# A change to a kernel

A Trainium2 kernel in raw Bass. Each change is traced through the code before it is run; then its result is given, and at the end why.

## The inputs

The reference program's inputs, by name, type and shape:

~~~text
x: float32 [64, 32, 512]
itok_Bx16_0_63: int32 [64, 16]
itok_B_207_1644: int32 [64]
itok_B_0_7: int32 [64]
itok_B_0_23: int32 [64]
itok_B_4_50: int32 [64]
L0_cond_Wq: float32 [4096, 512]
L0_cond_Wk: float32 [1024, 512]
L0_cond_Wv: float32 [1024, 512]
L0_cond_Wo: float32 [512, 4096]
L0_cond_q_norm_w: float32 [128]
L0_cond_k_norm_w: float32 [128]
L0_cond_k_cache: float32 [64, 32, 8, 128]
L0_cond_v_cache: float32 [64, 32, 8, 128]
L1_cond_W: float32 [512, 512]
L1_cond_Wr: float32 [8, 512]
L1_cond_A: float32 [8, 16, 512]
L1_cond_B: float32 [8, 512, 16]
L2_cond_W: float32 [512, 512]
L2_cond_b: float32 [512]
L2_cond_lora_As: float32 [32, 512, 16]
L2_cond_lora_Bs: float32 [32, 16, 512]
L3_cond_A: float32 [64, 512, 16]
L3_cond_B: float32 [64, 16, 512]
~~~

## The kernel

This version passes the check below. Parts that the changes do not touch are left out, as marked.

~~~python
from contextlib import ExitStack
import numpy as np
import concourse.bass as bass
from concourse import mybir
from concourse.alu_op_type import AluOpType as ALU
ACT = mybir.ActivationFunctionType
AX = mybir.AxisListType
F32 = mybir.dt.float32
F32R = mybir.dt.float32r
I32 = mybir.dt.int32
U32 = mybir.dt.uint32
P = 128
B, S, D = 64, 32, 512
DC = D // P
TOK = B * S
TB = P // S
NT = TOK // P
HQ, HK, HD = 32, 8, 128
REP = HQ // HK
NPP, PSIZE, PAGES = 16, 32, 64
L = NPP * PSIZE
KEYS = L + S
KC = L // P
ROWS = REP * S
QUARTER = 4
SLICE = 512
NQ, NK, NV = HQ * HD // SLICE, HK * HD // SLICE, HK * HD // SLICE
NSL = NQ + NK + NV
HS = SLICE // HD
SLOTS = NPP + 2
O_BYTES = 2 * HK * ROWS * 4
WO_EARLY = 24
HI_EARLY = 20
SPLIT_FROM = 6
HALF = HD // 2
SCALE = float(HD) ** -0.5
RMS_EPS = 1e-6
NEG = -1e30
E, R1 = 8, 16
LANG_BIAS = 5.0
MOE_SCALING = 2.0
R2, LORA_SCALING = 16, 2.0
R3 = 16
ER = E * R1
LOWS = TB * R2
CH = 8
NCH = HQ // CH
TWO_PI = 6.283185307179586
TWO_PI_HI, TWO_PI_LO = 6.28125, 0.0019353071795864769
ROUND = 12582912.0
PI_IN = 3.1415925
def at_least(engine, sem, value):
    if not (isinstance(value, int) and value <= 0):
        engine.wait_ge(sem, value)
def o_start(nc):
    return (nc.sbuf_usable_end - O_BYTES) // 32 * 32
def hi_start(nc):
    return o_start(nc) - HI_EARLY * D * 4
def decoder(nc, x_t, x_rows, w_qkv, wo_t, q_norm_w, k_norm_w, inv_freq, k_pages, v_rows, block_table, seqlens,
            lang, slot2, slot3, w1_t, wr_a_t, b1_rows, w2_t, bias2, a2_rows, b2_rows, b3_rows, a3_rows, out):
    with ExitStack() as whole:
        def sem(name):
            return whole.enter_context(nc.semaphore(name))
        ident = whole.enter_context(nc.sbuf_tensor("ident", [P, P], F32))
        wo_start = nc.sbuf_base
        wo_early = whole.enter_context(nc.sbuf_tensor("wo_early", [P, WO_EARLY, D], F32))
# ... lines 67 to 71 left out
        q_dram = nc.dram_tensor("q_spill", (B, HD, HQ * S), F32, kind="Internal").ap()
        k_dram = nc.dram_tensor("k_spill", (B, HD, HK * S), F32, kind="Internal").ap()
        v_dram = nc.dram_tensor("v_spill", (TOK, HK * HD), F32, kind="Internal").ap()
        o_dram = nc.dram_tensor("o_spill", (B, HD, HQ * S), F32, kind="Internal").ap()
        with nc.Block() as block, ExitStack() as ctx:
            def sb(name, shape, dt=F32):
                return ctx.enter_context(nc.sbuf_tensor(name, shape, dt))
            q_start = nc.sbuf_base
            q_t = sb("q_t", [P, 2, HK, ROWS])
            k_start = nc.sbuf_base
            k_t = sb("k_t", [P, 2, SLOTS, HK, PSIZE])
# ... lines 83 to 94 left out
            def load_keys(sp, b, par):
                sp.dma_start(k_t[:, par, NPP].rearrange("p g n -> p (g n)"),
                             k_dram[bass.ds(b, 1)].rearrange("b d n -> (b d) n")).then_inc(qk_in[par], 16)
                _, page = nc.values_load_multi_w_load_instructions(
                    pages[0:1, bass.ds(b * NPP, NPP)], engines=[mybir.EngineType.SP], min_val=0,
                    max_val=PAGES - 1, skip_runtime_bounds_check_because="the table names pages of the cache")
                for i in range(NPP):
                    sp.dma_start(k_t[:, par, i].rearrange("p g n -> p (g n)"),
                                 k_pages[bass.ds(page[i], 1)].rearrange("b d n -> (b d) n")).then_inc(qk_in[par], 16)
            def load_queries(sp, b, par):
                sp.dma_start(q_t[:, par].rearrange("p g n -> p (g n)"),
                             q_dram[bass.ds(b, 1)].rearrange("b d n -> (b d) n")).then_inc(qk_in[par], 16)
            def name_values(b, par):
                nc.gpsimd.tensor_add(v_row[:, par], page_row[:, bass.ds(b * KC, KC)],
                                     in_page_i[:, :].broadcast_to([P, KC])).then_inc(v_named, 1)
            def gather_values(pool, par, c):
                pool.indirect_dma_start(
                    out=v_c[:, par, c], out_offset=None, in_=v_rows[:, :],
                    in_offset=bass.IndirectOffsetOnAxis(ap=v_row[:, par, c:c + 1], axis=0)).then_inc(v_in[par], 16)
            raw = nc.alloc_sbuf_tensor_at("raw", [P, 2, TB * CH * S], F32, offset=q_start)
            place = [k_start]
            def after(name, shape, halves=""):
                at, n = place[0], int(np.prod(shape[1:])) * 4
                place[0] = at + n
                whole_one = nc.alloc_sbuf_tensor_at(name, shape, F32, offset=at)
                return (whole_one, nc.alloc_sbuf_tensor_at(halves, shape, F32R, offset=at)) if halves else whole_one
# ... lines 121 to 139 left out
            def load_chunk(sp, t, c):
                src = o_dram[bass.ds(t * TB, TB), :, c * CH * S:(c + 1) * CH * S]
                sp.dma_start(raw[:, c % 2].rearrange("p (b n) -> p b n", b=TB), src.rearrange("b d n -> d b n"))\
                    .then_inc(raw_in[c], 16)
            def split_upper(act, t, c):
                act.wait_ge(raw_in[c], 16 * t + 16)
                nc.scalar.activation(o_hi[:, c % 2].rearrange("p h (b s) -> p b h s", s=S),
                                     raw[:, c % 2].rearrange("p (b h s) -> p b h s", b=TB, s=S), ACT.Copy)\
                    .then_inc(o_hi_done, 1)
            def split_lower(dve, t, c):
                dve.wait_ge(o_hi_done, t * NCH + c + 1)
                nc.vector.tensor_tensor(o_lo[:, c % 2].rearrange("p h (b s) -> p b h s", s=S),
                                        raw[:, c % 2].rearrange("p (b h s) -> p b h s", b=TB, s=S),
                                        o_hi[:, c % 2].bitcast(F32).rearrange("p h (b s) -> p b h s", s=S),
                                        ALU.subtract).then_inc(o_split, 1)
            def load_x(sp, t):
                sp.dma_start(x1[:, :], x_rows[bass.ds(t * P, P), :]).then_inc(x_rows_in, 16)
            def load_first(sp):
                load_x(sp, 0)
                sp.dma_start(wr_a[:, :, :], wr_a_t).then_inc(w_small_in, 16)
                sp.dma_start(b1[:, :], b1_rows).then_inc(w_small_in, 16)
            def load_late(sp):
                sp.dma_start(wo_late[:, :, :], wo_t[:, WO_EARLY:HQ, :]).then_inc(wo_in, 16)
            def load_weights(sp, w2):
                sp.dma_start(w1[:, :, :], w1_t).then_inc(w_small_in, 16)
                sp.dma_start(w2[:, :, :], w2_t).then_inc(w_small_in, 16)
                sp.dma_start(bias[:, :], bias2.partition_broadcast(P)).then_inc(w_small_in, 16)
            stored = [sem("stored0"), sem("stored1")]
            loads = (load_keys, load_queries, name_values, gather_values)
            projected, copied = project(nc, block, sem, ident, *tables, q_t, k_t, v_c, v_named, wo_early, wo_start, stored, loads, x_t, w_qkv, q_norm_w, k_norm_w,
                    inv_freq, block_table, seqlens, q_dram, k_dram, v_dram)
            own_summed, o_out = attend(nc, block, sem, projected, copied, ident, *tables, q_t, k_t, v_c, qk_in, v_in, v_named, wo_early, wo_in, lo_early, hi_early,
                   hi_early_done, early_split, stored, o_stored, loads, load_chunk, load_first, load_late, split_upper, split_lower, wo_t,
                   v_dram, o_dram)
            ctx.close()
            buffers = (raw, wo_late, lo_late, w1, w1_lo, o_hi, o_lo, o_split, wr_a, b1, b1_lo, bias, x1, up2, up2_lo, down2)
            finish(nc, block, sem, own_summed, o_out, ident, wo_early, wo_in, lo_early, hi_early, early_split, o_stored, buffers, q_start, early_bytes,
                   raw_in, x_rows_in, w_small_in, load_chunk, load_x, load_weights, split_upper, split_lower, lang, slot2, slot3, a2_rows, b2_rows, b3_rows, a3_rows, out)
def project(nc, block, sem, ident, seq_f, pages, page_row, in_page_i, key_index, q_t, k_t, v_c, v_named, wo_early, wo_start, stored, loads,
            x_t, w_qkv, q_norm_w, k_norm_w, inv_freq, block_table, seqlens, q_dram, k_dram, v_dram):
    MM_BANKS = 4
    ORDER = [NQ + NK, *range(NQ + NK), *range(NQ + NK + 1, NSL)]
    KIND = ["q" if i < NQ else "k" if i < NQ + NK else "v" for i in ORDER]
    TILES = NSL * NT
    GROUPS = NT // QUARTER
    QKS = (NQ + NK) * NT
    assert KIND[0] == KIND[-1] == "v" and "v" not in KIND[1:-1]
    with ExitStack() as ctx:
        def sb(name, shape, dt=F32):
            return ctx.enter_context(nc.sbuf_tensor(name, shape, dt))
        def part(buffer, start, shape, dt=F32):
            names = " ".join(f"d{i}" for i in range(len(shape) - 1))
            sizes = {f"d{i}": n for i, n in enumerate(shape[1:])}
            n = int(np.prod(shape[1:]))
            ap = buffer[:, start:start + n]
            ap = ap if dt == F32 else ap.bitcast(dt)
            return ap.rearrange(f"p ({names}) -> p {names}", **sizes)
        TRIG = NT * HALF
        k_halves = [k_t[:, i].rearrange("p s g n -> p (s g n)") for i in range(2)]
        v_flat = v_c[:, :, :, :].rearrange("p i c n -> p (i c n)")
        wo_flat = wo_early[:, :, :].rearrange("p h n -> p (h n)")
        X_RAW = 2 * DC * QUARTER * P
        x_raw = part(k_halves[0], 0, [P, 2, DC, QUARTER * P])
        freq = part(k_halves[0], X_RAW, [P, HALF])
        seq_i = part(k_halves[0], X_RAW + HALF, [P, B], I32)
        pos = part(k_halves[0], X_RAW + HALF + B, [P, NT])
        in_page = part(k_halves[0], X_RAW + HALF + B + NT, [P, 1])
        smalls = X_RAW + HALF + B + NT + 1
        eps = part(k_halves[0], smalls, [P, 1])
        sumsq, rms, rstd = (part(k_halves[0], smalls + 1 + i * 2 * HS, [P, 2, HS]) for i in range(3))
        w_raw = part(k_halves[1], 0, [P, 2, DC, SLICE])
        part_s = part(k_halves[1], 2 * DC * SLICE, [P, HS, HD])
        norm_q = part(k_halves[0], smalls + 1 + 6 * HS, [P, HD])
        norm_k = part(k_halves[0], smalls + 1 + 6 * HS + HD, [P, HD])
        tabs = [part(v_flat, i * NT * HD, [P, NT, HD]) for i in range(4)]
        straight, crossed = {"q": tabs[0], "k": tabs[1]}, {"q": tabs[2], "k": tabs[3]}
        part_c = part(q_t[:, 0].rearrange("p g n -> p (g n)"), 0, [P, 2, HS, HD])
        roped = part(q_t[:, 1].rearrange("p g n -> p (g n)"), 0, [P, 2, HS, HD])
        x_hi = nc.alloc_sbuf_tensor_at("x_hi", [P, DC, TOK], F32R, offset=wo_start)
        stage = part(wo_flat, DC * TOK, [P, 2, QUARTER * SLICE])
        x_lo = sb("x_lo", [P, DC, TOK], F32R)
        w_hi = sb("w_hi", [P, 2, DC, SLICE], F32R)
        w_lo = sb("w_lo", [P, 2, DC, SLICE], F32R)
        minus_norm = sb("minus_norm", [P, 2, HALF])
        squares = sb("squares", [P, 2, HS, HD])
        normed = sb("normed", [P, 2, HS, HD])
        angle, turns = (buf[:, :, :, :].rearrange("p i h d -> p (i h d)").rearrange("p (t n) -> p t n", n=HALF)
                        for buf in (squares, normed))
        reduced = part(q_t[:, 0].rearrange("p g n -> p (g n)"), 0, [P, NT, HALF])
        key_i = part(q_t[:, 1].rearrange("p g n -> p (g n)"), 0, [P, L], I32)
        cos, sin = straight["k"][:, :, HALF:HD], crossed["k"][:, :, HALF:HD]
        acc = [ctx.enter_context(nc.psum_tensor(f"acc{i}", [P, SLICE], F32)) for i in range(MM_BANKS)]
        flip = [ctx.enter_context(nc.psum_tensor(f"flip{i}", [P, SLICE], F32)) for i in range(2)]
        load_keys, load_queries, name_values, gather_values = loads
        PIECES = [(0, 1), (1, 2)] + [(t, t + 2) for t in range(2, NT, 2)]
        X_DONE = [sum(hi <= QUARTER * (q + 1) for _, hi in PIECES) for q in range(NT // QUARTER)]
        LATE = {1: 4, 3: 5, 5: 6, 7: 7, 9: 8}
        SINES_AT = (8, 10)
        def piece(k):
            lo, hi = PIECES[k]
            q = lo // QUARTER
            return slice(lo * P, hi * P), q, slice((lo - q * QUARTER) * P, (hi - q * QUARTER) * P)
        angles_in, consts_in = sem("angles_in"), sem("consts_in")
        x_first = sem("x_first")
        w_first = [sem(f"w_first{c}") for c in range(DC)]
# ... lines 245 to 267 left out
        roped_done = sem("roped_done")
        flipped = sem("flipped")
        staged_qk = sem("staged_qk")
        staged_v = sem("staged_v")
        def kind(n):
            return KIND[n // NT] if 0 <= n < TILES else None
        def is_qk(n):
            return kind(n) in ("q", "k")
        def qk_before(n):
            return min(max(n - NT, 0), QKS)
        def v_before(n):
            return min(n, NT) + max(n - NT - QKS, 0)
        def group_of(n):
            return n // QUARTER
        def w_landed(engine, s):
            engine.wait_ge(w_in[s % 2], 16 * (s // 2 + s % 2))
        def split_wait(engine, s):
            if s == 0:
                engine.wait_ge(first_split, DC)
            else:
                engine.wait_ge(w_split, DC * s)
        def acc_of(n):
            return acc[n % MM_BANKS]
        @block.sync
        def _(sp):
# ... lines 293 to 307 left out
            def first_batch(par):
                if par == 0:
                    for i in range(2):
                        sp.wait_ge(stored[i], 16 * (NSL - 1) * GROUPS // 2)
                    sp.wait_ge(x_split, len(PIECES))
                    sp.wait_ge(flipped, QKS)
                    sp.wait_ge(tables_k, 4)
                    split_wait(sp, NSL - 1)
                load_keys(sp, par, par)
                load_queries(sp, par, par)
            def follow_weights(s):
                if s + 2 < NSL:
                    split_wait(sp, s)
                    sp.dma_start(w_raw[:, s % 2], w_qkv[ORDER[s + 2]]).then_inc(w_in[s % 2], 16)
            def store(s, g):
# ... lines 323 to 330 left out
                else:
                    sp.wait_ge(staged_qk, qk_before(last))
                    to, at = (q_dram, i * HS * S) if KIND[s] == "q" else (k_dram, (i - NQ) * HS * S)
                    dst = to[g * QUARTER * TB:(g + 1) * QUARTER * TB, :, at:at + HS * S]
                    sp.dma_start(dst.rearrange("b d n -> d b n"),
                                 buf.rearrange("p (b n) -> p b n", n=HS * S)).then_inc(stored[g % 2], 16)
            for s in range(NSL):
                follow_weights(s)
                for g in range(GROUPS):
                    store(s, g)
                    if s == NSL - 1 and g < 2:
                        first_batch(g)
        @block.gpsimd
        def _(pool):
            nc.gpsimd.memset(ident[:, :], 0.0).then_inc(ident_done, 1)
            pool.wait_ge(ident_done, 1)
            nc.gpsimd.affine_select(out=ident[:, :], in_=ident[:, :], compare_op=ALU.not_equal, fill=1.0,
                                    base=0, pattern=[[-1, P]], channel_multiplier=1).then_inc(ident_done, 1)
            pool.wait_ge(ident_done, 2)
# ... lines 350 to 359 left out
            def split(s, c):
                par = s % 2
                if c == 0:
                    w_landed(pool, s)
                    at_least(pool, mm_done, NT * (s - 1))
                nc.gpsimd.tensor_copy(w_hi[:, par, c], w_raw[:, par, c]).then_inc(w_hi_done, 1)
                pool.wait_ge(w_hi_done, DC * s + c + 1)
                nc.gpsimd.tensor_sub(w_lo[:, par, c], w_raw[:, par, c], w_hi[:, par, c].bitcast(F32))\
                    .then_inc(w_split, 1)
            def table(to, trig, w, done):
                nc.gpsimd.tensor_mul(to, trig[:, :, :], w.unsqueeze(1).broadcast_to([P, NT, HALF])).then_inc(done, 1)
            def key_table(k):
                if k == 1:
                    pool.wait_ge(straight_q_done, 2)
                if k % 2:
                    pool.wait_ge(tables_k, k)
                to, trig, w = ((straight["k"][:, :, 0:HALF], cos, norm_k[:, 0:HALF]),
                               (cos, cos, norm_k[:, HALF:HD]),
                               (crossed["k"][:, :, 0:HALF], sin, minus_norm[:, 1]),
                               (sin, sin, norm_k[:, 0:HALF]))[k]
                table(to, trig, w, tables_k)
# ... lines 381 to 390 left out
            def cross(n):
                m, i, t = qk_before(n), n % 2, n % NT
                if m == (NQ * NT):
                    pool.wait_ge(tables_k, 4)
                pool.wait_ge(drained, m + 1)
                at_least(pool, roped_done, m - 1)
                cr = crossed[kind(n)]
                for lo, hi in ((0, HALF), (HALF, 0)):
                    last = nc.gpsimd.tensor_mul(
                        part_c[:, i, :, lo:lo + HALF], normed[:, i, :, hi:hi + HALF],
                        cr[:, t, lo:lo + HALF].unsqueeze(1).broadcast_to([P, HS, HALF]))
                last.then_inc(crossed_done, 1)
            for n in range(NT, TILES + 2):
                s, t = n // NT + 1, n % NT
                if is_qk(n - 2):
                    cross(n - 2)
                if t in (3, 6, 9, 12) and s < NSL:
                    split(s, t // 3 - 1)
            pool.wait_ge(roped_done, QKS)
# ... lines 410 to 418 left out
        def _(act):
            def upper(k):
                cols, q, raw = piece(k)
                if k < 2:
                    act.wait_ge(x_first, 16)
                else:
                    act.wait_ge(x_in[q % 2], 16 * (q // 2 + 1))
                nc.scalar.activation(x_hi[:, :, cols], x_raw[:, q % 2, :, raw], ACT.Copy).then_inc(x_hi_done, 1)
            def sine(i):
                act.wait_ge(angles_done, i + 1)
                nc.scalar.activation((sin, cos)[i], (reduced, angle)[i], ACT.Sin).then_inc(trig_done, 1)
            def wait_stage(n):
                if n % QUARTER == 0:
                    g = group_of(n)
                    at_least(act, stored[g % 2], 16 * (g // 2))
            def stage_of(n):
                t = n % QUARTER
                return stage[:, group_of(n) % 2, t * SLICE:(t + 1) * SLICE]
            def stage_turned(n):
                act.wait_ge(flipped, qk_before(n) + 1)
                wait_stage(n)
                nc.scalar.activation(stage_of(n).rearrange("p (b h s) -> p b h s", h=HS, s=S),
                                     flip[n % 2][:, :].rearrange("p (h b s) -> p b h s", h=HS, s=S), ACT.Copy)\
                    .then_inc(staged_qk, 1)
            def stage_values(n):
                act.wait_ge(mm_done, n + 1)
                wait_stage(n)
                nc.scalar.activation(stage_of(n), acc_of(n)[:, :], ACT.Copy).then_inc(staged_v, 1)
            def drain(n):
                m, i = qk_before(n), n % 2
                act.wait_ge(summed, m + 1)
                nc.scalar.activation(rms[:, i], sumsq[:, i], ACT.Sqrt, bias=eps[:, 0:1], scale=1.0 / HD)\
                    .then_inc(rooted, 1)
                act.wait_ge(rstd_done, m + 1)
                at_least(act, roped_done, m - 1)
                for h in range(HS):
                    last = nc.scalar.activation(normed[:, i, h], acc_of(n)[:, h * HD:(h + 1) * HD], ACT.Copy,
                                                scale=rstd[:, i, h:h + 1])
                last.then_inc(drained, 1)
            def square(n):
                act.wait_ge(mm_done, n + 1)
                nc.scalar.activation(squares[:, n % 2], acc_of(n)[:, :].rearrange("p (h d) -> p h d", d=HD),
                                     ACT.Square).then_inc(squared, 1)
            upper(0)
            for c in range(DC):
                act.wait_ge(w_first[c], 16)
                nc.scalar.activation(w_hi[:, 0, c], w_raw[:, 0, c], ACT.Copy).then_inc(w_hi_done, 1)
            for k in range(1, 4):
                upper(k)
            for n in range(TILES + 4):
                if is_qk(n - 4):
                    stage_turned(n - 4)
                if is_qk(n - 1):
                    drain(n - 1)
                if is_qk(n):
                    square(n)
                elif kind(n) == "v":
                    stage_values(n)
                if n in LATE:
                    upper(LATE[n])
                if n in SINES_AT:
                    sine(SINES_AT.index(n))
        @block.vector
        def _(dve):
            steps = [0]
            def link(ins):
                steps[0] += 1
                ins.then_inc(table_step, 1)
                dve.wait_ge(table_step, steps[0])
            def lower(k):
                cols, q, raw = piece(k)
                dve.wait_ge(x_hi_done, k + 1)
                nc.vector.tensor_tensor(x_lo[:, :, cols], x_raw[:, q % 2, :, raw], x_hi[:, :, cols].bitcast(F32),
                                        ALU.subtract).then_inc(x_split, 1)
            nc.vector.memset(eps[:, :], RMS_EPS)
            lower(0)
            for c in (0, 2):
# ... lines 496 to 504 left out
            for i in range(TB):
                q = slice(PSIZE * i, PSIZE * (i + 1))
                last = nc.vector.tensor_scalar(pos[q, :], seq_f[q, i::TB], in_page[q, 0:1], None, ALU.add)
            link(last)
            link(nc.vector.tensor_tensor(angle, pos.unsqueeze(2).broadcast_to([P, NT, HALF]),
                                         freq.unsqueeze(1).broadcast_to([P, NT, HALF]), ALU.mult))
            link(nc.vector.tensor_scalar(turns, angle, 1.0 / TWO_PI, ROUND, ALU.mult, ALU.add))
            lower(4)
            link(nc.vector.tensor_scalar(turns, turns, ROUND, None, ALU.subtract))
            link(nc.vector.scalar_tensor_tensor(out=reduced, in0=turns, scalar=-TWO_PI_HI, in1=angle,
                                                op0=ALU.mult, op1=ALU.add))
            link(nc.vector.scalar_tensor_tensor(out=reduced, in0=turns, scalar=-TWO_PI_LO, in1=reduced,
                                                op0=ALU.mult, op1=ALU.add))
            nc.vector.tensor_scalar(reduced, reduced, PI_IN, -PI_IN, ALU.min, ALU.max).then_inc(angles_done, 1)
            lower(5)
            dve.wait_ge(angles_done, 1)
            link(nc.vector.tensor_scalar(turns, reduced, TWO_PI / 4, -TWO_PI, ALU.is_gt, ALU.mult))
            link(nc.vector.scalar_tensor_tensor(out=angle, in0=reduced, scalar=TWO_PI / 4, in1=turns,
                                                op0=ALU.add, op1=ALU.add))
            nc.vector.tensor_scalar(angle, angle, PI_IN, -PI_IN, ALU.min, ALU.max).then_inc(angles_done, 1)
            dve.wait_ge(consts_in, 16 * 3)
# ... lines 526 to 538 left out
            dve.wait_ge(straight_q_done, 2)
            def go_straight(n):
                m, i, t = qk_before(n), n % 2, n % NT
                if m == NQ * NT:
                    dve.wait_ge(tables_k, 4)
                at_least(dve, roped_done, m)
                dve.wait_ge(drained, m + 1)
                nc.vector.tensor_tensor(part_s[:, :, :], normed[:, i],
                                        straight[kind(n)][:, t].unsqueeze(1).broadcast_to([P, HS, HD]),
                                        ALU.mult).then_inc(straight_done, 1)
            def invert(n):
                m, i = qk_before(n), n % 2
                dve.wait_ge(rooted, m + 1)
                nc.vector.reciprocal(rstd[:, i], rms[:, i]).then_inc(rstd_done, 1)
            def add(n):
                m, i = qk_before(n), n % 2
                dve.wait_ge(straight_done, m + 1)
                dve.wait_ge(crossed_done, m + 1)
                at_least(dve, flipped, m - 1)
                nc.vector.tensor_tensor(roped[:, i], part_s[:, :, :], part_c[:, i], ALU.add)\
                    .then_inc(roped_done, 1)
            def total(n):
                dve.wait_ge(squared, qk_before(n) + 1)
                nc.vector.tensor_reduce(sumsq[:, n % 2], squares[:, n % 2], AX.X, ALU.add).then_inc(summed, 1)
            for n in range(NT, TILES + 2):
                if is_qk(n - 2):
                    go_straight(n - 2)
                if is_qk(n - 1):
                    invert(n - 1)
                if is_qk(n - 2):
                    add(n - 2)
                if is_qk(n):
                    total(n)
        @block.tensor
        def _(pe):
            pe.wait_ge(ident_done, 2)
            def first_tile():
                toks, bank = slice(0, P), acc_of(0)[:, :]
                pe.wait_ge(x_hi_done, 1)
                for c in range(DC):
                    pe.wait_ge(w_hi_done, c + 1)
                    pe.matmul(bank, x_hi[:, c, toks], w_hi[:, 0, c], start=c == 0, stop=False)
                pe.wait_ge(x_split, 1)
                for c in range(DC):
                    pe.matmul(bank, x_lo[:, c, toks], w_hi[:, 0, c], start=False, stop=False)
                pe.wait_ge(first_split, DC)
                for c in range(DC):
                    last = pe.matmul(bank, x_hi[:, c, toks], w_lo[:, 0, c], start=False, stop=c == DC - 1)
                last.then_inc(mm_done, 1)
            def multiply(n):
                s, t = n // NT, n % NT
                if t == 0:
                    split_wait(pe, s)
                if s == 0 and t in dict(PIECES):
                    pe.wait_ge(x_split, [lo for lo, _ in PIECES].index(t) + 1)
                if is_qk(n - MM_BANKS):
                    pe.wait_ge(drained, qk_before(n - MM_BANKS) + 1)
                elif n >= MM_BANKS:
                    pe.wait_ge(staged_v, v_before(n - MM_BANKS) + 1)
                bank, toks = acc_of(n)[:, :], slice(t * P, (t + 1) * P)
                for c in range(DC):
                    pe.matmul(bank, x_hi[:, c, toks], w_hi[:, s % 2, c], start=c == 0, stop=False)
                    pe.matmul(bank, x_hi[:, c, toks], w_lo[:, s % 2, c], start=False, stop=False)
                    last = pe.matmul(bank, x_lo[:, c, toks], w_hi[:, s % 2, c], start=False, stop=c == DC - 1)
                last.then_inc(mm_done, 1)
            def turn(n):
                m, i = qk_before(n), n % 2
                pe.wait_ge(roped_done, m + 1)
                at_least(pe, staged_qk, m - 1)
                for h in range(HS):
                    last = pe.transpose(flip[i][:, h * P:(h + 1) * P], roped[:, i, h], ident[:, :])
                last.then_inc(flipped, 1)
            first_tile()
            for n in range(1, TILES):
                multiply(n)
                if is_qk(n - 3):
                    turn(n - 3)
        return mm_done, staged_v
def attend(nc, block, sem, projected, copied, ident, seq_f, pages, page_row, in_page_i, key_index, q_t, k_t, v_c, qk_in, v_in, v_named, wo_early,
           wo_in, lo_early, hi_early, hi_early_done, early_split, stored, o_stored, loads, load_chunk, load_first, load_late, split_upper,
           split_lower, wo_t, v_dram, o_dram):
    UNITS = 2 * HK
    PAIRS = B // 2
    BANK = 512
    CUT = 9
    QUAD = P // S
    QUADS = HK // QUAD
    SLOTS_P = QUAD
    LAG = 3
    OWN_AFTER = 6
    with ExitStack() as ctx:
        def sb(name, shape, dt=F32):
            return ctx.enter_context(nc.sbuf_tensor(name, shape, dt))
        def ps(name, shape):
            return ctx.enter_context(nc.psum_tensor(name, shape, F32))
# ... lines 634 to 647 left out
        def own_of(n):
            return own[:, n // QUAD % 2].rearrange("p u s -> p (u s)")
        def is_last(n):
            return n % QUAD == QUAD - 1
# ... lines 652 to 668 left out
        QK_DMAS = 2 + NPP
        WO_WITH = [range(0, 0), range(0, 2 * HS, HS), range(2 * HS, 4 * HS, HS), range(4 * HS, WO_EARLY, HS)]
        def over_pairs(engine, emit, tail):
            for p in range(PAIRS):
                emit(p, p == 0)
            tail(PAIRS)
        @block.sync
        def _(sp):
            def load_v_own(b, par):
                at_least(sp, own_summed, b - 1)
                for a in range(QUAD):
                    src = v_dram[bass.ds(b * S, S), :].rearrange("s (q a d) -> s q a d", a=QUAD, d=HD)[:, :, a]
                    sp.dma_start(v_own[a * S:(a + 1) * S, par], src).then_inc(v_own_in[par], 16)
            def store(b, par):
                sp.wait_ge(o_out, b * QUAD + QUAD)
                sp.dma_start(o_dram[bass.ds(b, 1)].rearrange("b d n -> (b d) n"),
                             o_t[:, par].rearrange("p g n -> p (g n)")).then_inc(o_stored[par], 16)
            def emit(p):
                for par in range(2):
                    b = p * 2 + par
                    early = isinstance(b, int)
                    if not (early and b < 2):
                        sp.wait_ge(scored, (b - 1) * HK)
                        load_keys(sp, b, par)
                        load_queries(sp, b, par)
                    load_v_own(b, par)
                    if early:
                        for h in WO_WITH[b]:
                            sp.dma_start(wo_early[:, h:h + HS], wo_t[:, h:h + HS, :]).then_inc(wo_in, 16)
                    if not (early and b < 2):
                        store(b - 2, par)
            for i in range(2):
# ... lines 701 to 718 left out
        def _(pool):
            pool.wait_ge(projected, NSL * NT)
            def split_weights(h):
                pool.wait_ge(wo_in, 16 * (WO_EARLY // HS))
                nc.gpsimd.tensor_copy(hi_early[:, h], wo_early[:, h]).then_inc(hi_early_done, 1)
                pool.wait_ge(hi_early_done, h + 1)
                nc.gpsimd.tensor_sub(lo_early[:, h], wo_early[:, h], hi_early[:, h].bitcast(F32)).then_inc(early_split, 1)
            def emit(p):
                for par in range(2):
                    b = p * 2 + par
                    pool.wait_ge(summed, (b - 1) * HK)
                    name_values(b, par)
                    pool.wait_ge(v_named, b + 1)
                    for c in range(KC):
                        at_least(pool, summed, (b - 1) * HK + c)
                        gather_values(pool, par, c)
                    if SPLIT_FROM <= b < SPLIT_FROM + HI_EARLY:
                        split_weights(b - SPLIT_FROM)
# ... lines 737 to 739 left out
        def _(act):
            def pt_evacuate(n, i):
                act.wait_ge(turned, n + 1)
                at_least(act, summed, n - 1)
                nc.scalar.activation(p_t[:, i].rearrange("p c n -> p (c n)"), pt[i][:, :], ACT.Copy).then_inc(pt_out, 1)
            def own_evacuate(quad):
                act.wait_ge(own_turned, quad + 1)
                at_least(act, own_summed, quad // QUADS)
                nc.scalar.activation(own_t[:, quad % QUADS], pt[0][:, 0:ROWS], ACT.Copy).then_inc(own_out, 1)
            def o_evacuate(b, bank):
                act.wait_ge(own_summed, b + 1)
                if bank == 0:
                    at_least(act, o_stored[b % 2], b // 2 * 16)
                to = o_t[:, b % 2].rearrange("p (q a) n -> p q a n", q=QUADS)[:, :, bank]
                nc.scalar.activation(to, o_banks[bank][:, 0:QUADS * ROWS].rearrange("p (q n) -> p q n", q=QUADS), ACT.Copy)\
                    .then_inc(o_out, 1)
            def emit(p, first):
                for j in range(UNITS):
                    n = p * UNITS + j
                    b = n // HK - 1
                    if b >= 0 and n % HK == QUAD:
                        o_evacuate(b, 0)
                    if n >= LAG:
                        pt_evacuate(n - LAG, (n - LAG) % 2)
                    if n >= OWN_AFTER and (n - OWN_AFTER) % QUAD == 0:
                        own_evacuate((n - OWN_AFTER) // QUAD)
                    if b >= 0 and QUAD <= n % HK < HK - 1:
                        o_evacuate(b, n % HK - QUAD + 1)
                    act.wait_ge(masked, n + 1)
# ... lines 769 to 771 left out
            def tail(p):
                n = p * UNITS
                for m in (n - 3, n - 2, n - 1):
                    pt_evacuate(m, m % 2)
                own_evacuate(n // QUAD - 1)
                for c in range(2):
                    split_upper(act, 0, c)
                for bank in range(QUAD):
                    o_evacuate(n // HK - 1, bank)
            over_pairs(act, emit, tail)
        @block.vector
        def _(dve):
            def invert(n, i):
                dve.wait_ge(weighed, n + 1)
                nc.vector.reciprocal(inv_sum[:, i:i + 1], row_sum[:, i:i + 1]).then_inc(inverted, 1)
            def normalise(j):
                inverse = inv_sum[:, j % 2:j % 2 + 1]
                nc.vector.tensor_scalar(own[:, j // QUAD % 2, j % QUAD], probs[:, j % SLOTS_P, L:KEYS], inverse, None, ALU.mult)\
                    .then_inc(normed, 1)
                nc.vector.tensor_scalar(probs[:, j % SLOTS_P, 0:L], probs[:, j % SLOTS_P, 0:L], inverse, None, ALU.mult)\
                    .then_inc(normed, 1)
            def emit(p, first):
# ... lines 794 to 797 left out
                for j in range(UNITS):
                    n = p * UNITS + j
                    par, g, i = j // HK, j % HK, j % 2
                    if g == 0:
# ... lines 802 to 804 left out
                        dve.wait_ge(masked_in, b + 1)
                    at_least(dve, turned, n - SLOTS_P + 1)
                    dve.wait_ge(scored, n + 1)
                    nc.vector.tensor_tensor_reduce(out=probs[:, j % SLOTS_P], in0=s_run, in1=mask[:, par], scale=-SCALE,
                                                   scalar=3.0e38, op0=ALU.add, op1=ALU.min,
                                                   accum_out=neg_max[:, i:i + 1]).then_inc(masked, 1)
                    if n >= 1:
                        if (n - 1) % QUAD == 0:
                            at_least(dve, own_turned, (n - 1) // QUAD - 1)
                        invert(n - 1, 1 - i)
                        dve.wait_ge(inverted, n)
                        normalise((j - 1) % UNITS)
            def tail(p):
                n = p * UNITS
                invert(n - 1, 1)
                dve.wait_ge(inverted, n)
                normalise(UNITS - 1)
                for c in range(2):
                    split_lower(dve, 0, c)
            over_pairs(dve, emit, tail)
        @block.tensor
        def _(pe):
            def score(n, p, j):
                par, g = j // HK, j % HK
                if g == 0:
                    pe.wait_ge(qk_in[par], 16 * QK_DMAS * (p + 1))
                at_least(pe, masked, n)
                if n == 0:
                    pe.wait_ge(copied, NV * NT - 2)
                for columns, slots in ((slice(BANK - CUT * PSIZE, BANK), slice(0, CUT)),
                                       (slice(BANK, BANK - CUT * PSIZE + KEYS), slice(CUT, NPP + 1))):
                    last = pe.matmul(s_bank[:, columns].rearrange("p (s t) -> p s t", t=PSIZE), q_t[:, par, g],
                                     k_t[:, par, slots, g], start=True, stop=True)
                last.then_inc(scored, 1)
            def weigh_values(n):
                par, g, i = n // HK % 2, n % HK, n % 2
                if g == 0:
                    pe.wait_ge(v_in[par], 16 * KC * (n // UNITS + 1))
                if g < QUAD:
                    at_least(pe, o_out, (n // HK - 1) * QUAD + g + 1)
                pe.wait_ge(pt_out, n + 1)
                for c in range(KC):
                    last = pe.matmul(o_of(n), v_c[:, par, c, g * HD:(g + 1) * HD], p_t[:, i, c], start=g < QUAD and c == 0,
                                     stop=False)
                last.then_inc(summed, 1)
            def o_of(n):
                q = n % HK // QUAD
                return o_banks[n % QUAD][:, q * ROWS:(q + 1) * ROWS]
            def weigh_own(b):
                pe.wait_ge(v_own_in[b % 2], 16 * QUAD * (b // 2 + 1))
                pe.wait_ge(own_out, (b + 1) * QUADS)
                for q in range(QUADS):
                    for a in range(QUAD):
                        rows = slice(a * S, (a + 1) * S)
                        last = pe.matmul(o_of(q * QUAD + a), v_own[rows, b % 2, q], own_t[rows, q], start=False,
                                         stop=q == QUADS - 1)
                last.then_inc(own_summed, 1)
            def turn_own(quad):
                pe.wait_ge(pt_out, (quad * QUAD + OWN_AFTER - LAG - 1) + 1)
                pe.transpose(pt[0][:, 0:ROWS], own_of(quad * QUAD), ident[:, :]).then_inc(own_turned, 1)
            def turn(n):
                i = n % 2
                at_least(pe, pt_out, n - 1)
                if n == 0:
                    pe.wait_ge(copied, NV * NT)
                pe.wait_ge(normed, 2 * n + 2)
                if n % QUAD == 0:
                    at_least(pe, own_out, n // QUAD)
                for c in range(KC):
                    last = pe.transpose(pt[i][:, c * ROWS:(c + 1) * ROWS], probs[:, n % SLOTS_P, c * P:(c + 1) * P], ident[:, :])
                last.then_inc(turned, 1)
            def emit(p, first):
                for j in range(UNITS):
                    n = p * UNITS + j
                    score(n, p, j)
                    if n >= OWN_AFTER and (n - OWN_AFTER) % QUAD == 0:
                        turn_own((n - OWN_AFTER) // QUAD)
                    if n >= LAG + 1:
                        weigh_values(n - LAG - 1)
                        if (n - LAG - 1) % HK == HK - 1:
                            weigh_own((n - LAG - 1) // HK)
                    if n >= 2:
                        turn(n - 2)
            def tail(p):
                n = p * UNITS
                weigh_values(n - 4)
                turn(n - 2)
                weigh_values(n - 3)
                turn(n - 1)
                weigh_values(n - 2)
                turn_own(n // QUAD - 1)
                weigh_values(n - 1)
                weigh_own(n // HK - 1)
            over_pairs(pe, emit, tail)
        return own_summed, o_out
def finish(nc, block, sem, own_summed, o_out, ident, wo_early, wo_in, lo_early, hi_early, early_split, o_stored, buffers, early_start, early_bytes,
           raw_in, x_rows_in, w_small_in, load_chunk, load_x, load_weights, split_upper, split_lower, lang, slot2, slot3, a2_rows, b2_rows, b3_rows, a3_rows, out):
    GATE_STEPS = 10
    assert R2 == R3
    with ExitStack() as ctx:
        def sb(name, shape, dt=F32):
            return ctx.enter_context(nc.sbuf_tensor(name, shape, dt))
        def ps(name, shape):
            return ctx.enter_context(nc.psum_tensor(name, shape, F32))
# ... lines 909 to 954 left out
        turn = ps("turn", [P, D])
# ... lines 956 to 973 left out
        LAYERS = 3
        WO_PIECE = 2
        FIRST_PIECE = HI_EARLY // WO_PIECE
        PIECES = range(FIRST_PIECE, HQ // WO_PIECE)
        POOL_PIECES = (FIRST_PIECE + 1, FIRST_PIECE + 5)
        CHUNK_AFTER = {FIRST_PIECE + 1: 2, FIRST_PIECE + 5: 3}
        def of_heads(early, late, h0, h1):
            return early[:, h0:h1] if h1 <= WO_EARLY else late[:, h0 - WO_EARLY:h1 - WO_EARLY]
        def low_width(layer):
            return (ER, LOWS, LOWS)[layer]
        def wo_raw(k):
            return of_heads(wo_early, wo_late, k * WO_PIECE, (k + 1) * WO_PIECE)
        def wo_lower(k):
            h0, h1 = k * WO_PIECE, (k + 1) * WO_PIECE
            return of_heads(lo_early, lo_late, h0, h1), wo_raw(k), hi_late[:, h0 - HI_EARLY:h1 - HI_EARLY].bitcast(F32)
        def split_before(pieces, k):
            return sum(i <= k for i in pieces)
        DVE_PIECES = [k for k in PIECES if k not in POOL_PIECES]
        @block.sync
        def _(sp):
            def follow_chunk(t, c):
                at_least(sp, o_split, t * NCH + c - 1)
                load_chunk(sp, t, c)
# ... lines 997 to 1010 left out
            def store(t):
                sp.wait_ge(x4_done, t + 1)
                sp.dma_start(out[bass.ds(t * P, P), :], x[:, :]).then_inc(out_stored, 16)
# ... lines 1014 to 1059 left out
            def add_bias(t):
                pool.wait_ge(x_turned, t * LAYERS + 2)
                nc.gpsimd.tensor_add(x[:, :], x[:, :], bias[:, :]).then_inc(x2b_done, 1)
            def lower_up(t, i):
                up, up_hi, up_lo = ups[i]
                pool.wait_ge(up_hi_done[i], t + 1)
                nc.gpsimd.tensor_sub(up_lo[:, :], up[:, :], up_hi[:, :].bitcast(F32)).then_inc(up_split[i], 1)
# ... lines 1067 to 1078 left out
        def _(act):
            def upper(t, c):
                at_least(act, chunk_done, t * NCH + c - 1)
                split_upper(act, t, c)
            def x_turn_out(t, layer):
                act.wait_ge(x_turned, t * LAYERS + layer + 1)
                nc.scalar.activation(x_t[:, :, :].rearrange("p c n -> p (c n)"), turn[:, :], ACT.Copy).then_inc(xt_out, 1)
                if layer < 2:
                    nc.scalar.activation(xt_hi[:, :, :].rearrange("p c n -> p (c n)"), turn[:, :], ACT.Copy).then_inc(xt_hi_done, 1)
            def low_turn_out(t, layer):
                n = 2 * low_width(layer)
                act.wait_ge(low_turned, t * LAYERS + layer + 1)
                nc.scalar.activation(low_t[:, :, :].rearrange("p i n -> p (i n)")[:, 0:n], turn[:, 0:n], ACT.Copy)\
                    .then_inc(low_out, 1)
            def upper_up(t, i):
                up, up_hi, _ = ups[i]
                act.wait_ge(up_in[i], (t + 1) * 16 * 2 * TB)
                nc.scalar.activation(up_hi[:, :], up[:, :], ACT.Copy).then_inc(up_hi_done[i], 1)
            def chain(t, ahead, beyond):
# ... lines 1098 to 1113 left out
                if beyond:
                    upper(t + 2, 1)
            act.wait_ge(wo_in, 16 * (WO_EARLY // HS))
            for k in PIECES:
                if k * WO_PIECE == WO_EARLY:
                    act.wait_ge(wo_in, 16 * (WO_EARLY // HS + 1))
                h0 = k * WO_PIECE - HI_EARLY
                nc.scalar.activation(hi_late[:, h0:h0 + WO_PIECE], wo_raw(k), ACT.Copy).then_inc(wo_hi_done, 1)
# ... lines 1122 to 1136 left out
        def _(dve):
            def lower(t, c):
                split_lower(dve, t, c)
            def lower_x(t, layer):
                dve.wait_ge(xt_hi_done, t * 2 + layer + 1)
                nc.vector.tensor_tensor(xt_lo[:, :, :], x_t[:, :, :], xt_hi[:, :, :].bitcast(F32), ALU.subtract)\
                    .then_inc(xt_lo_done, 1)
            def halve_low(t, layer):
                n, step = low_width(layer), t * 2 * LAYERS + 2 * layer
                dve.wait_ge(low_step, step + 1)
                nc.vector.tensor_copy(low_halves[:, 0:n], low[:, 0:n]).then_inc(low_step, 1)
                dve.wait_ge(low_step, step + 2)
                nc.vector.tensor_tensor(low_halves[:, n:2 * n], low[:, 0:n], low_halves[:, 0:n].bitcast(F32), ALU.subtract)\
                    .then_inc(low_done, 1)
            def result(t):
                dve.wait_ge(wide_done, t * LAYERS + 3)
                nc.vector.tensor_tensor(x[:, :], wide[:, :], x[:, :], ALU.add).then_inc(x4_done, 1)
            def chain(t, par, before, ahead, beyond):
                links = [0]
                def link(ins):
                    links[0] += 1
                    ins.then_inc(gate_step, 1)
                    dve.wait_ge(gate_step, t * GATE_STEPS + links[0])
# ... lines 1160 to 1162 left out
                dve.wait_ge(x_rows_in, t * 16 + 16)
                nc.vector.tensor_tensor(x1[:, :], projs[par][:, :], x1[:, :], ALU.add).then_inc(x1_done, 1)
                if before:
                    result(t - 1)
# ... lines 1167 to 1184 left out
                assert links[0] == GATE_STEPS
                nc.vector.tensor_tensor(gates[:, :], gates[:, :], gates1[:, :], ALU.add).then_inc(gates_done, 1)
                dve.wait_ge(gates_done, t + 1)
                nc.vector.tensor_tensor(low[:, :].rearrange("p (e r) -> p e r", r=R1),
# ... lines 1189 to 1194 left out
                at_least(dve, out_stored, t * 16)
                nc.vector.tensor_tensor(x[:, :], wide[:, :], x1[:, :], ALU.add).then_inc(x2_done, 1)
                lower_x(t, 1)
                dve.wait_ge(slim_done, t * LAYERS + 2)
# ... lines 1199 to 1204 left out
                dve.wait_ge(x2b_done, t + 1)
                nc.vector.tensor_tensor(x[:, :], wide[:, :], x[:, :], ALU.add).then_inc(x3_done, 1)
                if beyond:
                    lower(t + 2, 0)
# ... lines 1209 to 1235 left out
        HEAD_START = 4
# ... lines 1237 to 1262 left out
                def fill(n):
                    for h in range(at[0], at[0] + n):
                        if h < HQ and ahead:
                            heads(t + 1, 1 - par, h, h + 1)
                        elif h >= HQ and beyond:
                            heads(t + 2, par, h - HQ, h - HQ + 1)
                    at[0] += n
# ... lines 1270 to 1331 left out
def kernel(**inputs):
# ... lines 1333 to 1336 left out
    def chunked(w):
        return w.T.reshape(DC, P, -1).transpose(1, 0, 2)
# ... lines 1339 to 1368 left out
    args = [nc.dram_tensor(f"in_{k}", v.shape, mybir.dt.from_np(v.dtype), kind="ExternalInput").ap()
            for k, v in arrays.items()]
    out = nc.dram_tensor("out_x", (TOK, D), F32, kind="ExternalOutput").ap()
# ... lines 1372 to 1375 left out
~~~

## The check

Each version is built for the chip and then run in the instruction-level simulator with its race detector on. The run must end, and the outputs must be finite and agree with the reference within bounds. A version can fail by a data race, a semaphore race, a deadlock, NaN or inf, wrong values, a read of memory that it has not written, or a refusal by the build. The simulator fills memory that was never written with NaN and refuses most reads of bytes that still belong to an earlier tile.

## Change 1, to the kernel above

~~~diff
--- before.py
+++ after.py
@@ -178,6 +178,7 @@
 def project(nc, block, sem, ident, seq_f, pages, page_row, in_page_i, key_index, q_t, k_t, v_c, v_named, wo_early, wo_start, stored, loads,
             x_t, w_qkv, q_norm_w, k_norm_w, inv_freq, block_table, seqlens, q_dram, k_dram, v_dram):
     MM_BANKS = 4
+    ROPED = 4
     ORDER = [NQ + NK, *range(NQ + NK), *range(NQ + NK + 1, NSL)]
     KIND = ["q" if i < NQ else "k" if i < NQ + NK else "v" for i in ORDER]
     TILES = NSL * NT
@@ -214,7 +215,6 @@
         tabs = [part(v_flat, i * NT * HD, [P, NT, HD]) for i in range(4)]
         straight, crossed = {"q": tabs[0], "k": tabs[1]}, {"q": tabs[2], "k": tabs[3]}
         part_c = part(q_t[:, 0].rearrange("p g n -> p (g n)"), 0, [P, 2, HS, HD])
-        roped = part(q_t[:, 1].rearrange("p g n -> p (g n)"), 0, [P, 2, HS, HD])
         x_hi = nc.alloc_sbuf_tensor_at("x_hi", [P, DC, TOK], F32R, offset=wo_start)
         stage = part(wo_flat, DC * TOK, [P, 2, QUARTER * SLICE])
         x_lo = sb("x_lo", [P, DC, TOK], F32R)
@@ -223,6 +223,7 @@
         minus_norm = sb("minus_norm", [P, 2, HALF])
         squares = sb("squares", [P, 2, HS, HD])
         normed = sb("normed", [P, 2, HS, HD])
+        roped = sb("roped", [P, ROPED, HS, HD])
         angle, turns = (buf[:, :, :, :].rearrange("p i h d -> p (i h d)").rearrange("p (t n) -> p t n", n=HALF)
                         for buf in (squares, normed))
         reduced = part(q_t[:, 0].rearrange("p g n -> p (g n)"), 0, [P, NT, HALF])
@@ -466,14 +467,16 @@
             for k in range(1, 4):
                 upper(k)
             for n in range(TILES + 4):
-                if is_qk(n - 4):
-                    stage_turned(n - 4)
+                if is_qk(n - 6):
+                    stage_turned(n - 6)
                 if is_qk(n - 1):
                     drain(n - 1)
                 if is_qk(n):
                     square(n)
-                elif kind(n) == "v":
+                elif kind(n) == "v" and n < NT:
                     stage_values(n)
+                if kind(n - 2) == "v" and n - 2 >= NT:
+                    stage_values(n - 2)
                 if n in LATE:
                     upper(LATE[n])
                 if n in SINES_AT:
@@ -554,8 +557,8 @@
                 m, i = qk_before(n), n % 2
                 dve.wait_ge(straight_done, m + 1)
                 dve.wait_ge(crossed_done, m + 1)
-                at_least(dve, flipped, m - 1)
-                nc.vector.tensor_tensor(roped[:, i], part_s[:, :, :], part_c[:, i], ALU.add)\
+                at_least(dve, flipped, m - ROPED + 1)
+                nc.vector.tensor_tensor(roped[:, n % ROPED], part_s[:, :, :], part_c[:, i], ALU.add)\
                     .then_inc(roped_done, 1)
             def total(n):
                 dve.wait_ge(squared, qk_before(n) + 1)
@@ -606,13 +609,15 @@
                 pe.wait_ge(roped_done, m + 1)
                 at_least(pe, staged_qk, m - 1)
                 for h in range(HS):
-                    last = pe.transpose(flip[i][:, h * P:(h + 1) * P], roped[:, i, h], ident[:, :])
+                    last = pe.transpose(flip[i][:, h * P:(h + 1) * P], roped[:, n % ROPED, h], ident[:, :])
                 last.then_inc(flipped, 1)
             first_tile()
             for n in range(1, TILES):
                 multiply(n)
-                if is_qk(n - 3):
-                    turn(n - 3)
+                if n % 2 == 0:
+                    for m in (n - 5, n - 4):
+                        if is_qk(m):
+                            turn(m)
         return mm_done, staged_v
 def attend(nc, block, sem, projected, copied, ident, seq_f, pages, page_row, in_page_i, key_index, q_t, k_t, v_c, qk_in, v_in, v_named, wo_early,
            wo_in, lo_early, hi_early, hi_early_done, early_split, stored, o_stored, loads, load_chunk, load_first, load_late, split_upper,
~~~

### Trace

1. The diff, in order.
 - `ROPED = 4` is added.
 - `roped` leaves `q_t[:, 1]` and becomes `sb("roped", [P, ROPED, HS, HD])`, allocated after `normed`.
 - ACT: `stage_turned` lags 6 tiles instead of 4. The closing V tiles are staged two trips later; the opening 16 are staged as before.
 - DVE `add`: the slot is `n % ROPED` and the wait is `flipped >= m - ROPED + 1`.
 - PE `turn`: reads slot `n % ROPED`. Turns run in pairs `n - 5`, `n - 4` on even `n`; before, one turn `n - 3` ran per tile.

2. Constants: TOK = 2048, NT = 16, DC = 4, HS = 4, NSL = 12, TILES = 192, QKS = 160. Q/K tiles are 16..175; V tiles are 0..15 and 176..191.

3. Turn coverage. At n = 20 the pair is 15 (V, skipped) and 16. At n = 100 it is 95 and 96. At n = 180 it is 175 and 176 (V, skipped). Each Q/K tile is turned once, in order, so `flipped` reaches 160. The ACT loop runs to n = 195; `stage_turned(175)` falls at 181 and `stage_values(191)` at 193. Coverage is complete.

4. Does the four-slot ring overwrite a slot that PE still reads? `add(k)` with index m writes slot k % 4, last used by tile k - 4 with index m - 4. That tile's flip brings `flipped` to m - 3, and the wait asks for `m - ROPED + 1` = m - 3. `last.then_inc(flipped, 1)` sits on the last transpose, and the Trainium skill's TensorE page states that matmuls complete in program order. The line `at_least(dve, flipped, m - ROPED + 1)` covers the write.

5. Can the paired turns deadlock? Take n = 100.
 - `multiply(100)` waits for `drained` of tile 96, which comes from ACT trip 97. `turn(95)` and `turn(96)` then need `staged_qk` through tiles 93 and 94.
 - Tile 94 is staged on ACT trip 100, whose first wait is the flip of 94. That flip was issued in the pair at n = 98 (93, 94), so it does not need the present pair.
 - `add(96)` needs the flip of 92, from the pair at n = 96.
 - ACT trip 99 needs `mm_done` 100, from `multiply(99)`, already issued.
 No cycle appears. `flip[i]` alternates with n % 2, and `staged_qk >= m - 1` protects its previous tile.

6. Does the tail block?
 - `multiply(180)` waits for `staged_v` 17, from ACT trip 178. That trip begins with `stage_turned(172)`, flipped in the pair at n = 176.
 - `multiply(183)` needs tile 179, from trip 181. That trip begins with `stage_turned(175)`, flipped at n = 180.
 - For staging, tile 176 is group 44 in slot 0 and waits for `stored[0] >= 352`, the 22 even groups through 42. Group 42's last tile, 171, is staged on trip 177. Tile 180 is on trip 182 and needs group 43, finished on trip 181.
 Every producer precedes its consumer.

7. Handover to attention: `score` waits for `copied >= 30`, meaning tile 189 staged on trip 191, after `stage_turned(175)` on trip 181. ACT is strict FIFO on the skill's PSUM page, so the flip reads end before that count arrives. The PSUM allocations of `attend` are left out, so their exact overlap is not judged.

8. New operands: `roped` is F32 in SBUF with 128 partitions. Its slot shape [P, 4, 128] matches `part_s` and `part_c[:, i]`, and each transpose takes [P, 128]. `add` writes each slot before `turn` reads it, through `roped_done`. These operands are legal. Vacating `q_t[:, 1]` only removes a writer.

9. Does the new buffer fit? It adds 4 × 4 × 128 × 4 = 8192 bytes per partition. Much else here is aliased into existing buffers, for example `stage` ending at 8192 + 4096 = 12288 floats, exactly all of `wo_early`. The total is therefore worth forming in bytes, using printed shapes:
 - `ident`: 512
 - `wo_early`, 24 × 512 × 4: 49152, running 49664
 - `q_t`, 2 × 8 × 128 × 4: 8192, running 57856
 - `k_t`, 2 × 18 × 8 × 32 × 4: 36864, running 94720
 - `v_c`, at least the four tables in `v_flat`, 4 × 16 × 128 × 4: 32768, running 127488. Its indexing `[par, c, g * HD]` gives the same 2 × 4 × 1024 floats.
 - `x_lo`, 4 × 2048 × 4: 32768, running 160256
 - `w_hi` and `w_lo`, 16384 each: running 193024
 - `minus_norm`: 512, running 193536
 - `squares` and `normed`, 4096 each: running 201728
 - `roped`: 8192, running 209920
 `x_hi`, `raw` and the `part` views take bytes already counted.

10. Are there further bytes live beside these? `pages[0:1, bass.ds(b * NPP, NPP)]` is indexed to b = 63, so its row holds 1024 values; at four bytes each that is 4096. `page_row[:, bass.ds(b * KC, KC)]` needs 256 values; at four bytes each that is 1024. Both are handed to `project` and used again in attention by `load_keys` and `name_values`. They must survive the reuse of Q, K, V and `wo_early`, and so cannot hide in those buffers. Their declarations are left out, but the indices fix these minimum lengths, four-byte elements assumed. The sum becomes 215040, before `seq_f`, `key_index` and `in_page_i`.

11. The limit: the skill's SBUF page gives 224 KiB active less 16 KiB of descriptor scratch, about 208 KiB, or 212992 bytes. The sum exceeds it by at least 2048 bytes. Without `roped` the same sum is 206848, which leaves 6144 bytes for the remaining tables, so the passing version fits the same limit. Could the freed bytes in `q_t[:, 1]` offset this? No: `q_t` keeps its full declared size, and `key_i` still views that half. The new allocation has no room.

12. Weighing. The ring, the paired turns, the staging lag and the tail all close on printed waits. The remaining fault is space: the `roped` allocation carries the project stage past the usable SBUF, and this would be met at build time before any instruction runs. The uncertainty is the exact usable end and the unprinted table declarations. The forecast is a refusal by the build.

Verdict before the run: the build refuses it (chance of passing: 14 in 100).

### Result

The version passed the check. It also gave the right result on a Trainium2 chip.

## Why change 1 passed

A near version deadlocked:

~~~text
DeadlockException: Deadlock detected!
simulate(): machine quiescent with 18 timeline(s) still parked — deadlock:
  Core 0: ACT waits for SP, SP waits for ACT.
  The program has branches, so an instruction said to be still to come may never run.
  Core 0: ACT is stuck at I-3309 (Activation, kernel.py:447): stored0 (Sem118) is 336 and must be >= 352. SP I-192 (DMACopy, kernel.py:336) would add 16, but
~~~

From that version to this one:

~~~diff
--- before.py
+++ after.py
@@ -474,6 +474,8 @@
                 if is_qk(n):
                     square(n)
-                elif kind(n) == "v":
+                elif kind(n) == "v" and n < NT:
                     stage_values(n)
+                if kind(n - 2) == "v" and n - 2 >= NT:
+                    stage_values(n - 2)
                 if n in LATE:
                     upper(LATE[n])
~~~

The tightest place is the end of ACT's Q/K staging, where the lag grew from 4 tiles to 6. `wait_stage(176)` belongs to group 44 and asks for `stored[0]` >= 16 × 22 = 352. That count needs group 42 stored, and its last tile, 171, is staged by `stage_turned(n - 6)` on ACT trip 177. ACT issues in order, so `stage_values(176)` must come after `stage_turned(171)`, which opens that trip. The guard `if kind(n - 2) == "v" and n - 2 >= NT:` puts it on trip 178.

The near version kept `elif kind(n) == "v":`, so ACT reached `stage_values(176)` on trip 176, before staging tile 171. SP could not store group 42, and `stored0` stayed at 336, the 21 even groups through 40. The message shows that pair: 336, must be >= 352, ACT and SP each waiting. Only group 44's first tile asks for 352 there, so the line is pinned. At lag 4, tile 171 was staged on trip 175.

The next slot holds too: tile 180 goes on trip 182 and needs group 43, whose tile 175 is staged on trip 181. The paired turns supply the flips: 172 at n = 176, 175 at n = 180. The rule comes from the code's counts and the message.

The trace in hindsight. The forecast was wrong, through steps 10 to 12; step 12 called space the remaining fault, and the pass shows that there was none. The products and the running sum of 209920 recount correctly. Step 10 then added 5120 bytes from the index extents of `pages` and `page_row`, assuming four-byte elements in storage of their own. Step 11 set 215040 against exactly 212992, although the skill page says only "≈208 KiB" and the code takes its end from `nc.sbuf_usable_end`, whose value is not printed. The pass shows that the allocations fit, so at least one of those assumptions is false; which one, the result does not tell. The printed code did not allow the sum to be set against a limit: it reads the end from the builder, and the declarations of `pages` and `page_row` are left out. A margin of 2048 bytes built on such inputs could not carry a build refusal.

Step 6 was right and did the deciding work: it traced 352, group 42 and trips 177 and 178. Steps 5 and 7 also recount correctly.

To carry over. When a staging lag on an in-order engine grows, check that the next kind of tile using the same ring is delayed enough that its slot wait asks only for tiles that engine has already staged. Do not forecast a space refusal from a small excess over an approximate limit with inferred table sizes.
